# A change to a kernel

A Trainium2 kernel in raw Bass. Each change is traced through the code before it is run; then its result is given, and at the end why.

## The inputs

The reference program's inputs, by name, type and shape:

~~~text
x: float32 [32, 100, 256]
ctx_1024: float32 [32, 361, 256]
L0_xattn_Wq: float32 [256, 256]
L0_xattn_bq: float32 [256]
L0_xattn_Wk: float32 [256, 256]
L0_xattn_bk: float32 [256]
L0_xattn_Wv: float32 [256, 256]
L0_xattn_bv: float32 [256]
L0_xattn_gamma: float32 [256]
L0_xattn_beta: float32 [256]
L0_ffn_ln_g: float32 [256]
L0_ffn_ln_b: float32 [256]
L0_ffn_rW: float32 [256, 8]
L0_ffn_rb: float32 [8]
L0_ffn_W1: float32 [8, 256, 512]
L0_ffn_b1: float32 [8, 512]
L0_ffn_W2: float32 [8, 512, 256]
L0_ffn_b2: float32 [8, 256]
~~~

## The kernel

This version passes the check below. Parts that the changes do not touch are left out, as marked.

~~~python
import concourse.bass as bass
from concourse import mybir
from contextlib import ExitStack
FP32 = mybir.dt.float32
BF16 = mybir.dt.bfloat16
I32 = mybir.dt.int32
U32 = mybir.dt.uint32
ALU = mybir.AluOpType
ACT = mybir.ActivationFunctionType
AXIS = mybir.AxisListType
B, Q, D = 32, 100, 256
KEYS = 361
H, DH = 16, 16
E, HF = 8, 512
EPS = 1e-5
KT = 3
KPAD = KT * 128
LAST = KEYS - 2 * 128
PROD = [0, 0, 0, 1, 1, 2]
QPART = [0, 1, 2, 0, 1, 0]
ROWS = 16 * len(PROD)
MROWS = ROWS + 3
# ... lines 23 to 28 stand in the diff
class Batch:
    def __init__(self, turn, c):
        self.index = turn * 3 + c if c or isinstance(turn, int) else turn * 3
        self.slot = c % 3
        self.turn = turn + c // 3 if c // 3 else turn
        self.known = isinstance(turn, int)
    def valid(self):
        return not self.known or 0 <= self.index < B
class Tile:
    def __init__(self, turn, c):
        self.known = isinstance(turn, int)
        self.base, self.c = turn, c
        self.index = turn * 2 + c if c or self.known else turn * 2
        self.slot = c % 2
        self.turn = turn + c // 2 if c // 2 else turn
    def later(self, n):
        return Tile(self.base, self.c + n)
def after(eng, sem, value):
# ... lines 47 to 52 stand in the diff
    with eng.Fori(first, 10) as turn:
        for r in range(3):
            iteration(turn, r)
    for i in range(30, 35):
        iteration(0, i)
def build(nc, x, ctx_t, wq_t, bq, wk_t, bk, wv_t, bv, gamma, beta, ln_g, ln_b, rw, rb, w1, b1, w2, b2,
          ident_d, route_c, sum_c, kscr, qscr, zscr, zf_d, y_d, out):
    es = ExitStack()
    with es:
        def sem(name):
            return es.enter_context(nc.semaphore(name))
        def sb(stack, name, shape, dt=FP32):
            return stack.enter_context(nc.sbuf_tensor(name, shape, dt))
        def pb(stack, name, shape, dt=FP32):
            return stack.enter_context(nc.psum_tensor(name, shape, dt))
        x_all = sb(es, "x_all", [Q, B, D])
# ... lines 69 to 73 left out
        mean0 = sb(es, "mean0", [Q, B])
        rstd0 = sb(es, "rstd0", [Q, B])
        x_loaded = [sem(f"x_loaded{k}") for k in range(4)]
        const_loaded = sem("const_loaded")
        N_CONST = 13
        w1_loaded = sem("w1_loaded")
        x2_step = sem("x2_step")
# ... lines 81 to 85 left out
        att = ExitStack()
        with att:
            stats0 = sb(att, "stats0", [Q, B, 6])
            ln0 = [sb(att, f"ln0_{k}", [Q, B]) for k in range(4)]
            ct = sb(att, "ct", [128, 3, 2, KPAD])
            wq_s = sb(att, "wq_s", [128, 2, D])
            wk_s = sb(att, "wk_s", [128, 2, D])
            wv_s = sb(att, "wv_s", [128, 2, D])
            bq_s = sb(att, "bq_s", [128, 2])
            bk_s = sb(att, "bk_s", [128, 2])
            bv_s = sb(att, "bv_s", [128, D])
# ... lines 97 to 107 stand in the diff
            v_aug = sb(att, "v_aug", [128, 3, KT * H, 32])
            negmax = sb(att, "negmax", [Q, H])
            m_part = sb(att, "m_part", [H, 3, Q], BF16)
            m_rest = sb(att, "m_rest", [H, Q])
            p_t = sb(att, "p_t", [128, 4, 4 * Q])
            zt_s = sb(att, "zt_s", [128, G * Q])
            den = sb(att, "den", [Q, H])
            rden = sb(att, "rden", [Q, H])
            zn = sb(att, "zn", [Q, H, DH])
            z_in = sb(att, "z_in", [Q, 3, D])
# ... lines 118 to 123 stand in the diff
            rstd = sb(att, "rstd", [Q, 1])
            half = sb(att, "half", [Q, 1])
            zf_s = sb(att, "zf_s", [Q, 3, D])
            zft = sb(att, "zft", [128, 2 * Q])
            s_row = [pb(att, f"s_row{k}", [128, 512]) for k in range(2)]
            s_t = [pb(att, f"s_t{k}", [128, 512]) for k in range(2)]
            pj = [pb(att, f"pj{k}", [128, 512]) for k in range(2)]
            zt = pb(att, "zt", [128, 512])
            tr = pb(att, "tr", [128, 512])
            ctx_loaded = [sem(f"ctx_loaded{k}") for k in range(3)]
            k_stored = [sem(f"k_stored{k}") for k in range(3)]
# ... lines 135 to 140 left out
            d_ready, dt_done, dt_copied = sem("d_ready"), sem("dt_done"), sem("dt_copied")
            q_done, k_done, v_done = sem("q_done"), sem("k_done"), sem("v_done")
            qh_ready, qm_ready, kh_ready, km_ready = sem("qh_ready"), sem("qm_ready"), sem("kh_ready"), sem("km_ready")
            q_rest_ready, q_low_ready = sem("q_rest_ready"), sem("q_low_ready")
            k_rest_ready, k_low_ready = sem("k_rest_ready"), sem("k_low_ready")
            v_biased, v_neg_ready, v_ready = sem("v_biased"), sem("v_neg_ready"), sem("v_ready")
            s_row_done, max_done = sem("s_row_done"), sem("max_done")
            mt_done, m_step = sem("mt_done"), sem("m_step")
            s_t_done, exp_done, p_ready, pv_done = sem("s_t_done"), sem("exp_done"), sem("p_ready"), sem("pv_done")
            zt_copied, zrow_done, z_step, tail_step = sem("zt_copied"), sem("zrow_done"), sem("z_step"), sem("tail_step")
            zf_stored = [sem(f"zf_stored{k}") for k in range(3)]
# ... lines 152 to 159 stand in the diff
            def _(sp):
                sp.dma_start(ident[:], ident_d).then_inc(const_loaded, 16)
                sp.dma_start(wq_s[:], wq_t).then_inc(const_loaded, 16)
                sp.dma_start(wk_s[:], wk_t).then_inc(const_loaded, 16)
                sp.dma_start(wv_s[:], wv_t).then_inc(const_loaded, 16)
                sp.dma_start(bq_s[:], bq).then_inc(const_loaded, 16)
                sp.dma_start(bk_s[:], bk).then_inc(const_loaded, 16)
                sp.dma_start(bv_s[:], bv.unsqueeze(0).broadcast_to([128, D])).then_inc(const_loaded, 16)
                for dst, src in zip(row_c, (gamma, beta, ln_g, ln_b)):
                    sp.dma_start(dst[:], src.unsqueeze(0).broadcast_to([Q, D])).then_inc(const_loaded, 16)
                sp.dma_start(rw_s[:], rw.rearrange("(c p) e -> p c e", p=128)).then_inc(const_loaded, 16)
                sp.dma_start(rb_s[:], rb.unsqueeze(0).broadcast_to([Q, E])).then_inc(const_loaded, 16)
                xv = x.rearrange("b q d -> q b d")
                for k in range(4):
                    sp.dma_start(x_all[:, 8 * k:8 * k + 8, :], xv[:, 8 * k:8 * k + 8, :]).then_inc(x_loaded[k], 16)
                def iteration(turn, i):
                    a, m, d, f = (Batch(turn, i + k) for k in (2, 1, -1, -3))
                    if f.valid():
# ... lines 178 to 250 stand in the diff
                def project(b, item):
                    if item == 0:
                        pe.wait_ge(d_ready, b.index + 1)
                        after(pe, v_biased, 2 * b.index - 1)
                        for c in range(2):
                            last = nc.tensor.transpose(pj[0][:, c * Q:c * Q + Q], drow[:, c * 128:c * 128 + 128], ident[0:Q, 0:Q])
                        last.then_inc(dt_done, 1)
# ... lines 258 to 265 left out
                    elif item < 4:
# ... lines 267 to 271 left out
                        for c in range(2):
                            last = nc.tensor.matmul(pj[t][:, 0:KEYS], wk_s[:, c, t * 128:t * 128 + 128],
                                                    ct[:, b.slot, c, 0:KEYS], start=(c == 0), stop=(c == 1))
                        last.then_inc(k_done, 1)
                    else:
                        n = item - 4
                        pe.wait_ge(k_rest_ready, 2 * b.index + 1 + n)
                        for kt in ((0, 1), (2,))[n]:
                            for c in range(2):
                                last = nc.tensor.matmul(pj[n][:, kt % 2 * D:kt % 2 * D + D], ct[:, b.slot, c, kt * 128:kt * 128 + 128],
                                                        wv_s[:, c, :], start=(c == 0), stop=(c == 1))
# ... lines 283 to 305 stand in the diff
                    if g == 0:
                        pe.wait_ge(v_ready, b.index + 1)
                        after(pe, zt_copied, b.index)
                    pe.wait_ge(p_ready, NG * b.index + g + 1)
                    kt, grp = g % KT, g // KT
                    n = LAST if kt == KT - 1 else 128
                    for j in range(4):
# ... lines 313 to 330 stand in the diff
                def router(f):
                    pe.wait_ge(zft_copied, f.index + 1)
                    for c in range(2):
# ... lines 334 to 360 stand in the diff
                def copy_parts(a, item):
                    if item == 0:
                        act.wait_ge(dt_done, a.index + 1)
                        after(act, q_done, a.index)
# ... lines 365 to 407 stand in the diff
                v = nc.vector
                dve.wait_ge(x_loaded[0], 16)
                dve.wait_ge(x_loaded[1], 16)
                dve.wait_ge(x_loaded[2], 16)
                dve.wait_ge(x_loaded[3], 16)
                dve.wait_ge(const_loaded, 16 * N_CONST)
                with dve.Fori(0, B) as b:
                    v.bn_stats(stats0[:, b, :], x_all[:, b, :]).then_inc(stats0_done, 1)
# ... lines 416 to 430 left out
                def rsqrt(step, out_, var, a, b_):
                    step(v.tensor_scalar(a.bitcast(I32), var.bitcast(I32), 1, None, ALU.logical_shift_right))
                    step(v.tensor_scalar(out_.bitcast(I32), a.bitcast(I32), -1.0, float(MAGIC), ALU.mult, ALU.add))
                    for _ in range(3):
                        step(v.tensor_tensor(a, out_, out_, ALU.mult))
                        step(v.tensor_tensor(a, a, var, ALU.mult))
# ... lines 437 to 481 stand in the diff
                        after(dve, mt_done, b.index)
                    v.tensor_reduce(negmax[:, h:h + 1], s_row[h % 2][0:Q, 0:KEYS], AXIS.X, ALU.max, negate=True).then_inc(max_done, 1)
                def max_parts(b):
                    n = M_STEPS * b.index
                    dve.wait_ge(mt_done, b.index + 1)
                    p = Batch(b.turn, b.slot - 1) if not b.known else Batch(0, b.index - 1)
                    if p.valid():
                        dve.wait_ge(m_stacked[p.slot], 48 * p.turn + 48)
                    v.tensor_copy(m_part[:, 0], tr[0:H, 0:Q]).then_inc(m_step, 1)
                    dve.wait_ge(m_step, n + 1)
                    v.tensor_tensor(m_rest[:], tr[0:H, 0:Q], m_part[:, 0], ALU.subtract).then_inc(m_step, 1)
                    dve.wait_ge(m_step, n + 2)
                    v.tensor_copy(m_part[:, 1], m_rest[:]).then_inc(m_step, 1)
                    dve.wait_ge(m_step, n + 3)
# ... lines 496 to 502 stand in the diff
                    dve.wait_ge(zrow_done, b.index + 1)
                    v.tensor_scalar(den[:], heads[:, :, DH], TINY, None, ALU.max).then_inc(z_step, 1)
                    dve.wait_ge(z_step, n + 1)
                    v.reciprocal(rden[:], den[:]).then_inc(z_step, 1)
                    dve.wait_ge(z_step, n + 2)
                    p = Batch(b.turn, b.slot - 1) if not b.known else Batch(0, b.index - 1)
                    if p.valid():
                        dve.wait_ge(z_stored[p.slot], 16 * p.turn + 16)
                    v.tensor_tensor(zn[:], heads[:, :, 0:DH], rden[:].unsqueeze(2).broadcast_to([Q, H, DH]),
                                    ALU.mult).then_inc(z_step, 1)
                def tail(b, part):
                    n = TAIL * b.index + TAIL_AT[part]
                    k = [n]
                    def step(ins):
                        k[0] += 1
                        ins.then_inc(tail_step, 1)
                        dve.wait_ge(tail_step, k[0])
                    def statistics(src):
                        step(v.bn_stats(st6[:], src))
# ... lines 522 to 576 stand in the diff
            w2_s = sb(ffn, "w2_s", [128, 4, E, D])
            b1_s = sb(ffn, "b1_s", [128, E, HF])
            b2_s = sb(ffn, "b2_s", [128, E, D])
            cst = sb(ffn, "cst", [Q, E + B + 128 + B])
# ... lines 581 to 686 left out
                def step(k):
                    more = not k.known or k.index + 1 < NT
                    e = expert(k.later(1)) if more else None
                    if not k.known or k.index + 2 < NT:
                        rows_transposed(k.later(2))
                    if more:
                        up(k.later(1), e)
                    hidden_transposed(k)
                    if not k.known or k.index >= 1:
                        down(k.later(-1))
# ... lines 697 to 715 left out
                def step(k):
                    if not k.known or k.index + 2 < NT:
                        up(k.later(2))
                    act.wait_ge(ht_done, k.index + 1)
                    after(act, down_done, k.index - 1)
                    nc.scalar.activation(hidt[:, k.slot], p_ht[k.slot][:], ACT.Copy).then_inc(ht_copied, 1)
                    if not k.known or k.index + 1 < NT:
                        gelu(k.later(1))
# ... lines 724 to 743 left out
                def step(k):
                    if not k.known or k.index + 4 < NT:
                        gather(k.later(4))
                    if k.known and k.index == 0:
                        return
                    k = k.later(-1)
                    pool.wait_ge(y_ready, k.index + 1 if k.known else scatters[k.slot])
                    pool.reg_add(scatters[1 - k.slot], scatters[k.slot], 1)
                    pool.indirect_dma_start(y_d, bass.IndirectOffsetOnAxis(idx_s[:, k.slot:k.slot + 1], 0), ys[:, k.slot, :], None,
                                            bounds_check=2 * B * Q - 1, oob_is_err=False).then_inc(scattered[k.slot], 16)
# ... lines 754 to 761 left out
                def step(ins):
                    n[0] += 1
                    ins.then_inc(route_step, 1)
                    dve.wait_ge(route_step, n[0])
# ... lines 766 to 882 left out
        with end:
# ... lines 884 to 897 left out
            def _(act):
                for m in range(PARTS):
                    act.wait_ge(sum_step, 2 * W * (m + 1))
                    act.dma_start(ov[:, m * W:m * W + W], x_all[:, m * W:m * W + W]).then_inc(out_stored, 16)
                act.wait_ge(out_stored, 16 * PARTS)
            @blk.vector
            def _(dve):
                for m in range(PARTS):
                    dve.wait_ge(y_loaded[m], 32)
                    for c in range(2):
                        for j in range(W):
# ... lines 909 to 928 stand in the diff
        "w1": p["ffn_W1"], "b1": p["ffn_b1"], "w2": p["ffn_W2"], "b2": p["ffn_b2"],
        "ident_d": np.eye(128, dtype=np.float32),
        "route_c": np.concatenate([np.tile(np.concatenate([np.arange(E, 0, -1), 128 * np.arange(B), np.arange(128)]), (Q, 1)),
                                   1 + np.arange(B) * Q + np.arange(Q)[:, None]], 1).astype(np.float32),
        "sum_c": np.concatenate([np.triu(np.ones((Q, Q)), 1), np.ones((Q, Q))], 1).astype(np.float32),
# ... lines 934 to 941 stand in the diff
    args["out"] = nc.dram_tensor("out_x", [B, Q, D], FP32, kind="ExternalOutput").ap()
    build(nc, **args)
    r = run_bass_kernel_spmd(nc, [{"in_" + k: np.ascontiguousarray(a) for k, a in arrays.items()}], core_ids=[0])
    return r.results[0]["out_x"]
~~~

## The check

Each version is built for the chip and then run in the instruction-level simulator with its race detector on. The run must end, and the outputs must be finite and agree with the reference within bounds. A version can fail by a data race, a semaphore race, a deadlock, NaN or inf, wrong values, a read of memory that it has not written, or a refusal by the build. The simulator fills memory that was never written with NaN and refuses most reads of bytes that still belong to an earlier tile.

## Change 1, to the kernel above

~~~diff
--- before.py
+++ after.py
@@ -23,6 +23,7 @@
 G = 4
 NG = G * KT
 TINY = 1e-30
+SCORES_LAG, GUARD_LAG, VALUES_LAG = 4, 5, 7
 MAGIC = 0x5F3759DF
 NT = (2 * B * Q + E * 127) // 128
 CH = 16
@@ -47,6 +48,8 @@
     if isinstance(value, int) and value <= 0:
         return
     eng.wait_ge(sem, value)
+def lagging(turn, i, s, lag):
+    return Batch(turn, i + (s - lag) // NG), (s - lag) % NG
 def pipeline(eng, iteration, first=1):
     for i in range(-2, 3 * first):
         iteration(0, i)
@@ -97,11 +100,11 @@
             row_c = [sb(att, f"row_c{k}", [Q, D]) for k in range(4)]
             drow = sb(att, "drow", [Q, D])
             dt_s = sb(att, "dt_s", [128, 2, Q])
-            q_part = sb(att, "q_part", [128, 3, 2, Q], BF16)
+            q_part = sb(att, "q_part", [128, 2, 3, Q], BF16)
             q_rest = sb(att, "q_rest", [128, 2, Q])
-            k_part = sb(att, "k_part", [128, 3, 2, KEYS], BF16)
+            k_part = sb(att, "k_part", [128, 2, 3, KEYS], BF16)
             k_rest = sb(att, "k_rest", [128, 2, KEYS])
-            k_stack = sb(att, "k_stack", [128, 3, H, KPAD], BF16)
+            k_stack = sb(att, "k_stack", [128, 3, H, KEYS], BF16)
             q_stack = sb(att, "q_stack", [128, 3, H, Q], BF16)
             v_raw = sb(att, "v_raw", [128, KT * H, DH])
             v_neg = sb(att, "v_neg", [128, KT * H, DH])
@@ -118,6 +121,10 @@
             u = sb(att, "u", [Q, D])
             y = sb(att, "y", [Q, D])
             t1 = sb(att, "t1", [Q, D])
+            nb0 = sb(att, "nb0", [Q, B])
+            td = sb(att, "td", [Q, D])
+            xbeta = sb(att, "xbeta", [Q, D])
+            v_pos = sb(att, "v_pos", [128, KT * H, DH])
             st6 = sb(att, "st6", [Q, 6])
             mv = sb(att, "mv", [Q, 2])
             var = sb(att, "var", [Q, 1])
@@ -152,8 +159,12 @@
             norm_ready, rstd_ready, pool_step, zf_ready = sem("norm_ready"), sem("rstd_ready"), sem("pool_step"), sem("zf_ready")
             norm_ready_y, norm_ready_t = sem("norm_ready_y"), sem("norm_ready_t")
             POOL_STEPS = 3
+            nb0_ready, td_ready, xbeta_ready = sem("nb0_ready"), sem("td_ready"), sem("xbeta_ready")
             zft_done, zft_copied, logits_done, logits_ready = sem("zft_done"), sem("zft_copied"), sem("logits_done"), sem("logits_ready")
             M_STEPS = 4
+            ROW_SLOTS = [(2 * s, 2 * s + 1) for s in range(6)] + [(6 + s,) for s in range(6, 10)] + [(), ()]
+            PROJECT_SLOTS = (0, 1, 2, 3, 5, 7)
+            Q_LOADS, K_LOADS = 16 * 3, 16 * len(PROD)
             Z_STEPS = 3
             blk = att.enter_context(nc.Block())
             @blk.sync
@@ -178,73 +189,85 @@
                         sp.wait_ge(zf_ready, f.index + 1)
                         sp.dma_start(zf_d[f.index], zf_s[:, f.slot]).then_inc(zf_stored[f.slot], 16)
                     if a.valid():
+                        after(sp, v_done, 2 * (a.index - 1))
+                        sp.dma_start(ct[:, a.slot, :, 0:KEYS], ctx_t[a.index]).then_inc(ctx_loaded[a.slot], 16)
+                        sp.wait_ge(q_low_ready, a.index + 1)
+                        sp.dma_start(qscr[a.slot].rearrange("t s r h k -> (r h) t s k"), q_part[:]).then_inc(q_stored[a.slot], 16)
+                        sp.wait_ge(k_low_ready, a.index + 1)
+                        sp.dma_start(kscr[a.slot].rearrange("t s r h k -> (r h) t s k"), k_part[:]).then_inc(k_stored[a.slot], 16)
                         after(sp, s_t_done, NG * (a.index - 2))
-                        sp.dma_start(ct[:, a.slot, :, 0:KEYS], ctx_t[a.index]).then_inc(ctx_loaded[a.slot], 16)
+                        sp.wait_ge(q_stored[a.slot], 16 * a.turn + 16)
+                        row = 0
+                        for n in (3, 2, 1):
+                            dst = q_stack[16 * row:16 * (row + n), a.slot].rearrange("r (t h) k -> r t (h k)", t=2)
+                            sp.dma_start(dst, qscr[a.slot, :, 0:n].rearrange("t s r h k -> (s r) t (h k)")).then_inc(q_stacked[a.slot], 16)
+                            row += n
+                        sp.wait_ge(k_stored[a.slot], 16 * a.turn + 16)
+                        for g, s in enumerate(PROD):
+                            dst = k_stack[16 * g:16 * g + 16, a.slot].rearrange("r (t h) k -> r t (h k)", t=2)
+                            sp.dma_start(dst, kscr[a.slot, :, s].rearrange("t r h k -> r t (h k)")).then_inc(k_stacked[a.slot], 16)
                     if d.valid():
                         sp.wait_ge(z_step, Z_STEPS * d.index + Z_STEPS)
                         sp.dma_start(zscr[d.slot].rearrange("h q w -> q h w"), zn[:]).then_inc(z_stored[d.slot], 16)
-                    if a.valid():
-                        sp.wait_ge(q_low_ready, a.index + 1)
+                    if m.valid():
+                        sp.wait_ge(m_step, M_STEPS * m.index + M_STEPS)
                         for s in range(3):
-                            sp.dma_start(qscr[a.slot, s], q_part[:, s]).then_inc(q_stored[a.slot], 16)
-                        sp.wait_ge(k_low_ready, a.index + 1)
-                        for s in range(3):
-                            sp.dma_start(kscr[a.slot, s], k_part[:, s]).then_inc(k_stored[a.slot], 16)
+                            sp.dma_start(q_stack[ROWS + s:ROWS + s + 1, m.slot], m_part[:, s]).then_inc(m_stacked[m.slot], 16)
                     if d.valid():
                         sp.wait_ge(z_stored[d.slot], 16 * d.turn + 16)
                         rows = zscr[d.slot].rearrange("h q w -> (h q w)").rearrange("(r n) -> r n", n=D)
                         sp.dma_start(z_in[:, d.slot], rows).then_inc(z_loaded[d.slot], 16)
-                    if a.valid():
-                        sp.wait_ge(q_stored[a.slot], 48 * a.turn + 48)
-                        for g, s in enumerate(QPART):
-                            src = qscr[a.slot, s].rearrange("(h d) t k -> d t h k", d=DH)
-                            dst = q_stack[16 * g:16 * g + 16, a.slot].rearrange("d (t h) k -> d t h k", t=2)
-                            sp.dma_start(dst, src).then_inc(q_stacked[a.slot], 16)
-                        sp.wait_ge(k_stored[a.slot], 48 * a.turn + 48)
-                        for g, s in enumerate(PROD):
-                            src = kscr[a.slot, s].rearrange("(h d) t k -> d t h k", d=DH)
-                            dst = k_stack[16 * g:16 * g + 16, a.slot, :, 0:KEYS].rearrange("d (t h) k -> d t h k", t=2)
-                            sp.dma_start(dst, src).then_inc(k_stacked[a.slot], 16)
-                    if m.valid():
-                        sp.wait_ge(m_step, M_STEPS * m.index + M_STEPS)
-                        for s in range(3):
-                            sp.dma_start(q_stack[ROWS + s:ROWS + s + 1, m.slot], m_part[:, s]).then_inc(m_stacked[m.slot], 16)
-                sp.wait_ge(memsets, 5)
+                sp.wait_ge(memsets, 4)
                 pipeline(sp, iteration)
                 for k in range(3):
                     sp.wait_ge(zf_stored[k], 16 * len(range(k, B, 3)))
             @blk.gpsimd
             def _(pool):
-                for n, (dst, fill) in enumerate(((ct[:, :, :, KEYS:KPAD], 0.0), (k_stack[:, :, :, KEYS:KPAD], 0.0),
-                                                 (k_stack[ROWS:128, :, :, 0:KEYS], 1.0), (v_aug[:, :, :, DH:32], 0.0),
+                for n, (dst, fill) in enumerate(((ct[:, :, :, KEYS:KPAD], 0.0), (k_stack[ROWS:128], 1.0), (v_aug[:, :, :, DH:32], 0.0),
                                                  (v_aug[:, :, :, DH:DH + 1], 1.0))):
                     nc.gpsimd.memset(dst, fill).then_inc(memsets, 1)
                     pool.wait_ge(memsets, n + 1)
                 nc.gpsimd.memset(half[:], -0.5).then_inc(memsets, 1)
-                pool.wait_ge(memsets, 6)
+                pool.wait_ge(memsets, 5)
                 for e in range(E):
                     pool.dma_start(w1_s[:, :, e, :], w1[e].rearrange("(c p) f -> p c f", p=128)).then_inc(w1_loaded, 16)
+                for k in range(4):
+                    pool.wait_ge(x_loaded[k], 16)
+                pool.wait_ge(const_loaded, 16 * N_CONST)
                 g = nc.gpsimd
                 def iteration(turn, i):
-                    e = Batch(turn, i - 2)
-                    if not e.valid():
-                        return
-                    n = POOL_STEPS * e.index
-                    for k in range(3):
+                    a, e = Batch(turn, i + 2), Batch(turn, i - 2)
+                    def inverse_deviation(k):
                         pool.wait_ge(norm_ready, 3 * e.index + k + 1)
                         g.tensor_tensor(rstd[:], var[:], half[:], ALU.pow).then_inc(rstd_ready, 1)
-                        if k == 0:
-                            pool.wait_ge(norm_ready_y, e.index + 1)
-                            g.tensor_tensor(y[:], y[:], row_c[0][:], ALU.mult).then_inc(pool_step, 1)
-                            pool.wait_ge(pool_step, n + 1)
-                            g.tensor_tensor(y[:], y[:], row_c[1][:], ALU.add).then_inc(pool_step, 1)
-                        elif k == 2:
-                            pool.wait_ge(norm_ready_t, e.index + 1)
-                            g.tensor_tensor(t1[:], t1[:], row_c[2][:], ALU.mult).then_inc(pool_step, 1)
-                            pool.wait_ge(pool_step, n + 3)
-                            after(pool, zft_done, e.index - 2)
-                            after(pool, zf_stored[e.slot], 16 * e.turn)
-                            g.tensor_tensor(zf_s[:, e.slot], t1[:], row_c[3][:], ALU.add).then_inc(zf_ready, 1)
+                    if e.valid():
+                        inverse_deviation(0)
+                        g.tensor_tensor(xbeta[:], x_all[:, e.index, :], row_c[1][:], ALU.add).then_inc(xbeta_ready, 1)
+                        pool.wait_ge(norm_ready_y, e.index + 1)
+                        g.tensor_tensor(y[:], y[:], row_c[0][:], ALU.mult).then_inc(pool_step, 1)
+                        pool.wait_ge(xbeta_ready, e.index + 1)
+                        pool.wait_ge(pool_step, POOL_STEPS * e.index + 1)
+                        g.tensor_tensor(y[:], y[:], xbeta[:], ALU.add).then_inc(pool_step, 1)
+                    if a.valid():
+                        pool.wait_ge(qm_ready, a.index + 1)
+                        g.tensor_tensor(q_part[:, :, 2], q_rest[:], q_part[:, :, 1], ALU.subtract).then_inc(q_low_ready, 1)
+                        pool.wait_ge(km_ready, a.index + 1)
+                        g.tensor_tensor(k_part[:, :, 2], k_rest[:], k_part[:, :, 1], ALU.subtract).then_inc(k_low_ready, 1)
+                    if e.valid():
+                        inverse_deviation(1)
+                    if e.valid():
+                        inverse_deviation(2)
+                        g.tensor_tensor(x_all[:, e.index, :], y[:], u[:], ALU.add).then_inc(x2_step, 1)
+                        pool.wait_ge(norm_ready_t, e.index + 1)
+                        g.tensor_tensor(t1[:], t1[:], row_c[2][:], ALU.mult).then_inc(pool_step, 1)
+                        pool.wait_ge(pool_step, POOL_STEPS * e.index + 3)
+                        after(pool, zft_done, e.index - 2)
+                        after(pool, zf_stored[e.slot], 16 * e.turn)
+                        g.tensor_tensor(zf_s[:, e.slot], t1[:], row_c[3][:], ALU.add).then_inc(zf_ready, 1)
+                    if a.valid():
+                        after(pool, pv_done, NG * (a.index - 2))
+                        pool.wait_ge(v_neg_ready, 2 * a.index + 2)
+                        g.tensor_tensor(v_aug[:, a.slot, :, 0:DH], v_pos[:], v_neg[:], ALU.add).then_inc(v_ready, 1)
                 pipeline(pool, iteration, first=2)
             @blk.tensor
             def _(pe):
@@ -283,23 +306,27 @@
                         last.then_inc(v_done, 1)
                 def score_rows(b, h):
                     if h == 0:
-                        pe.wait_ge(q_stacked[b.slot], 96 * b.turn + 96)
-                        pe.wait_ge(k_stacked[b.slot], 96 * b.turn + 96)
+                        pe.wait_ge(q_stacked[b.slot], Q_LOADS * b.turn + Q_LOADS)
+                        pe.wait_ge(k_stacked[b.slot], K_LOADS * b.turn + K_LOADS)
                     after(pe, max_done, H * b.index + h - 1)
                     nc.tensor.matmul(s_row[h % 2][0:Q, 0:KEYS], q_stack[0:ROWS, b.slot, h, :],
                                      k_stack[0:ROWS, b.slot, h, 0:KEYS], start=True, stop=True).then_inc(s_row_done, 1)
-                def max_transposed(b):
+                def max_transposed(b, d):
                     pe.wait_ge(max_done, H * b.index + H)
-                    after(pe, z_step, Z_STEPS * (b.index - 1))
-                    after(pe, logits_ready, b.index - 3)
+                    if d.valid():
+                        pe.wait_ge(z_step, Z_STEPS * (d.index + 1))
+                    else:
+                        after(pe, m_step, M_STEPS * b.index)
                     nc.tensor.transpose(tr[0:H, 0:Q], negmax[:], ident[0:Q, 0:Q]).then_inc(mt_done, 1)
                 def scores(b, g):
                     if g == 0:
                         pe.wait_ge(m_stacked[b.slot], 48 * b.turn + 48)
                     after(pe, exp_done, NG * b.index + g - 1)
+                    kt = g % KT
+                    n = LAST if kt == KT - 1 else 128
                     for j in range(4):
-                        h, kt = 4 * (g // KT) + j, g % KT
-                        last = nc.tensor.matmul(s_t[g % 2][:, j * Q:j * Q + Q], k_stack[0:MROWS, b.slot, h, kt * 128:kt * 128 + 128],
+                        h = 4 * (g // KT) + j
+                        last = nc.tensor.matmul(s_t[g % 2][0:n, j * Q:j * Q + Q], k_stack[0:MROWS, b.slot, h, kt * 128:kt * 128 + n],
                                                 q_stack[0:MROWS, b.slot, h, :], start=True, stop=True)
                     last.then_inc(s_t_done, 1)
                 def values(b, g):
@@ -313,18 +340,23 @@
                         last = nc.tensor.matmul(zt[32 * j:32 * j + 32, grp * Q:grp * Q + Q], v_aug[0:n, b.slot, kt * H + 4 * grp + j, :],
                                                 p_t[0:n, g % 4, j * Q:j * Q + Q], start=(kt == 0), stop=(kt == KT - 1))
                     last.then_inc(pv_done, 1)
-                def z_rows(b):
-                    pe.wait_ge(zt_copied, b.index + 1)
-                    if not (b.known and b.index == B - 1):
-                        pe.wait_ge(m_step, M_STEPS * (b.index + 1) + M_STEPS)
-                    after(pe, logits_ready, b.index - 2)
+                def z_rows(d, c, f):
+                    pe.wait_ge(zt_copied, d.index + 1)
+                    if f.valid():
+                        pe.wait_ge(logits_ready, f.index + 1)
+                    else:
+                        pe.wait_ge(m_step, M_STEPS * (c.index + 1))
                     for grp in range(G):
                         last = nc.tensor.transpose(tr[0:Q, grp * 128:grp * 128 + 128], zt_s[:, grp * Q:grp * Q + Q], ident[:])
                     last.then_inc(zrow_done, 1)
-                def zf_transposed(f, d):
+                def zf_transposed(f, c, d):
                     pe.wait_ge(zf_ready, f.index + 1)
-                    after(pe, z_step, Z_STEPS * (d.index + 1) if d.valid() else Z_STEPS * B)
-                    after(pe, logits_ready, f.index)
+                    if c.valid():
+                        pe.wait_ge(m_step, M_STEPS * (c.index + 1))
+                    else:
+                        after(pe, z_step, Z_STEPS * min(d.index, B))
+                        after(pe, logits_ready, f.index)
+                        pe.wait_ge(m_step, M_STEPS * B)
                     for c in range(2):
                         last = nc.tensor.transpose(tr[:, c * Q:c * Q + Q], zf_s[:, f.slot, c * 128:c * 128 + 128], ident[0:Q, 0:Q])
                     last.then_inc(zft_done, 1)
@@ -334,27 +366,31 @@
                         last = nc.tensor.matmul(tr[0:Q, 256:256 + E], zft[:, c * Q:c * Q + Q], rw_s[:, c, :], start=(c == 0), stop=(c == 1))
                     last.then_inc(logits_done, 1)
                 pe.wait_ge(const_loaded, 16 * N_CONST)
-                pe.wait_ge(memsets, 5)
+                pe.wait_ge(memsets, 4)
                 def iteration(turn, i):
                     a, b, c, d, f = (Batch(turn, i + k) for k in (2, 1, 0, -1, -3))
-                    for s in range(NG + 2):
-                        if c.valid() and s < NG:
-                            scores(c, s)
-                        if c.valid() and s >= 2:
-                            values(c, s - 2)
-                        if b.valid() and s < 8:
-                            score_rows(b, 2 * s)
-                            score_rows(b, 2 * s + 1)
-                        if a.valid() and s < 6:
-                            project(a, s)
-                        if d.valid() and s == 2:
-                            z_rows(d)
-                        if f.valid() and s == 5:
-                            zf_transposed(f, d)
-                        if f.valid() and s == 7:
+                    for s in range(NG):
+                        n, g = lagging(turn, i, s, SCORES_LAG)
+                        if n.valid():
+                            scores(n, g)
+                        heads = ROW_SLOTS[s] if b.valid() else ()
+                        if heads:
+                            score_rows(b, heads[0])
+                        if a.valid() and s in PROJECT_SLOTS:
+                            project(a, PROJECT_SLOTS.index(s))
+                        if d.valid() and s == 8:
+                            z_rows(d, c, f)
+                        if f.valid() and s == 4:
+                            zf_transposed(f, c, d)
+                        if f.valid() and s == 6:
                             router(f)
+                        n, g = lagging(turn, i, s, VALUES_LAG)
+                        if n.valid():
+                            values(n, g)
+                        if len(heads) > 1:
+                            score_rows(b, heads[1])
                         if b.valid() and s == 10:
-                            max_transposed(b)
+                            max_transposed(b, d)
                 pipeline(pe, iteration)
             @blk.scalar
             def _(act):
@@ -365,43 +401,53 @@
                         nc.scalar.activation(dt_s[:, :, :].rearrange("p c k -> p (c k)"), pj[0][:, 0:2 * Q], ACT.Copy).then_inc(dt_copied, 1)
                     elif item == 1:
                         act.wait_ge(q_done, a.index + 1)
-                        before = Batch(a.turn if not a.known else 0, 0)
                         for t in range(2):
-                            nc.scalar.activation(q_part[:, 0, t, :], pj[1][:, t * Q:t * Q + Q], ACT.Identity,
+                            nc.scalar.activation(q_part[:, t, 0, :], pj[1][:, t * Q:t * Q + Q], ACT.Identity,
                                                  bias=bq_s[:, t:t + 1]).then_inc(qh_ready, 1)
                     elif item < 4:
                         t = item - 2
                         act.wait_ge(k_done, 2 * a.index + 1 + t)
-                        nc.scalar.activation(k_part[:, 0, t, :], pj[t][:, 0:KEYS], ACT.Identity,
+                        nc.scalar.activation(k_part[:, t, 0, :], pj[t][:, 0:KEYS], ACT.Identity,
                                              bias=bk_s[:, t:t + 1]).then_inc(kh_ready, 1)
                     elif item == 4:
                         act.wait_ge(q_rest_ready, 2 * a.index + 2)
-                        nc.scalar.activation(q_part[:, 1], q_rest[:], ACT.Copy).then_inc(qm_ready, 1)
+                        nc.scalar.activation(q_part[:, :, 1], q_rest[:], ACT.Copy).then_inc(qm_ready, 1)
                     elif item == 5:
                         act.wait_ge(k_rest_ready, 2 * a.index + 2)
-                        nc.scalar.activation(k_part[:, 1], k_rest[:], ACT.Copy).then_inc(km_ready, 1)
+                        nc.scalar.activation(k_part[:, :, 1], k_rest[:], ACT.Copy).then_inc(km_ready, 1)
+                def normalised(b, dst, ready):
+                    nc.scalar.activation(dst[:], x_all[:, b.index, :], ACT.Identity, bias=nb0[:, bass.ds(b.index, 1)],
+                                         scale=rstd0[:, bass.ds(b.index, 1)]).then_inc(ready, 1)
                 def exponentials(b, g):
                     act.wait_ge(s_t_done, NG * b.index + g + 1)
                     after(act, pv_done, NG * b.index + g - 3)
-                    nc.scalar.activation(p_t[:, g % 4, :], s_t[g % 2][:, 0:4 * Q], ACT.Exp).then_inc(exp_done, 1)
+                    n = LAST if g % KT == KT - 1 else 128
+                    nc.scalar.activation(p_t[0:n, g % 4, :], s_t[g % 2][0:n, 0:4 * Q], ACT.Exp).then_inc(exp_done, 1)
                 act.wait_ge(const_loaded, 16 * N_CONST)
+                act.wait_ge(nb0_ready, 1)
                 def iteration(turn, i):
-                    a, p, c, d, f = (Batch(turn, i + k) for k in (2, 1, 0, -1, -3))
-                    if d.valid():
-                        act.wait_ge(pv_done, NG * d.index + NG)
-                        after(act, zrow_done, d.index)
-                        nc.scalar.activation(zt_s[:], zt[:, 0:G * Q], ACT.Copy).then_inc(zt_copied, 1)
+                    a, p, d, f = (Batch(turn, i + k) for k in (2, 1, -1, -3))
                     for s in range(NG):
-                        if c.valid():
-                            exponentials(c, s)
+                        if a.valid() and s == 0:
+                            normalised(a, drow, d_ready)
+                        n, g = lagging(turn, i, s, SCORES_LAG)
+                        if n.valid():
+                            exponentials(n, g)
+                        if d.valid() and s == 6:
+                            act.wait_ge(pv_done, NG * d.index + NG)
+                            after(act, zrow_done, d.index)
+                            nc.scalar.activation(zt_s[:], zt[:, 0:G * Q], ACT.Copy).then_inc(zt_copied, 1)
                         if f.valid() and s == 5:
                             act.wait_ge(zft_done, f.index + 1)
                             nc.scalar.activation(zft[:], tr[:, 0:2 * Q], ACT.Copy).then_inc(zft_copied, 1)
-                        if a.valid() and s < 6:
+                        if a.valid():
                             if s == 1 and p.valid():
-                                act.wait_ge(q_stored[p.slot], 48 * p.turn + 48)
-                                act.wait_ge(k_stored[p.slot], 48 * p.turn + 48)
-                            copy_parts(a, s)
+                                act.wait_ge(q_stored[p.slot], 16 * p.turn + 16)
+                                act.wait_ge(k_stored[p.slot], 16 * p.turn + 16)
+                            for item in {0: (0,), 1: (1,), 2: (2, 4), 3: (3,), 4: (5,)}.get(s, ()):
+                                copy_parts(a, item)
+                        if d.valid() and s == 8:
+                            normalised(d, td, td_ready)
                 pipeline(act, iteration)
             @blk.vector
             def _(dve):
@@ -437,45 +483,34 @@
                         step(v.tensor_scalar(b_, a, -0.5, 1.5, ALU.mult, ALU.add))
                         step(v.tensor_tensor(out_, out_, b_, ALU.mult))
                 rsqrt(step0, rstd0[:], ln0[0][:], ln0[1][:], ln0[2][:])
+                v.scalar_tensor_tensor(nb0[:], mean0[:], -1.0, rstd0[:], ALU.mult, ALU.mult).then_inc(nb0_ready, 1)
                 def projections(a, item):
-                    if item == 0:
-                        after(dve, dt_done, a.index)
-                        v.tensor_scalar(drow[:], x_all[:, a.index, :], mean0[:, bass.ds(a.index, 1)], rstd0[:, bass.ds(a.index, 1)],
-                                        ALU.subtract, ALU.mult).then_inc(d_ready, 1)
-                    elif item == 1:
+                    if item == 1:
                         for t in range(2):
                             dve.wait_ge(qh_ready, 2 * a.index + 2)
                             after(dve, q_low_ready, a.index)
-                            v.scalar_tensor_tensor(q_rest[:, t], pj[1][:, t * Q:t * Q + Q], bq_s[:, t:t + 1], q_part[:, 0, t, :],
+                            v.scalar_tensor_tensor(q_rest[:, t], pj[1][:, t * Q:t * Q + Q], bq_s[:, t:t + 1], q_part[:, t, 0, :],
                                                    ALU.add, ALU.subtract).then_inc(q_rest_ready, 1)
                     elif item < 4:
                         t = item - 2
                         dve.wait_ge(kh_ready, 2 * a.index + 1 + t)
                         after(dve, k_low_ready, a.index)
-                        v.scalar_tensor_tensor(k_rest[:, t], pj[t][:, 0:KEYS], bk_s[:, t:t + 1], k_part[:, 0, t, :],
+                        v.scalar_tensor_tensor(k_rest[:, t], pj[t][:, 0:KEYS], bk_s[:, t:t + 1], k_part[:, t, 0, :],
                                                ALU.add, ALU.subtract).then_inc(k_rest_ready, 1)
                     elif item == 4:
                         dve.wait_ge(v_done, 2 * a.index + 1)
-                        after(dve, v_ready, a.index)
                         bias2 = bv_s[:, :].unsqueeze(1).broadcast_to([128, 2, D])
                         v.tensor_tensor(v_raw[:, 0:2 * H, :].rearrange("p (t h) d -> p t (h d)", t=2), pj[0][:, :].rearrange("p (t n) -> p t n", t=2),
                                         bias2, ALU.add).then_inc(v_biased, 1)
-                        dve.wait_ge(qm_ready, a.index + 1)
-                        v.tensor_tensor(q_part[:, 2], q_rest[:], q_part[:, 1], ALU.subtract).then_inc(q_low_ready, 1)
                     elif item == 5:
                         dve.wait_ge(v_done, 2 * a.index + 2)
                         v.tensor_tensor(v_raw[:, 2 * H:3 * H, :].rearrange("p h d -> p (h d)"), pj[1][:, 0:D],
                                         bv_s[:, :], ALU.add).then_inc(v_biased, 1)
-                        dve.wait_ge(km_ready, a.index + 1)
-                        v.tensor_tensor(k_part[:, 2], k_rest[:], k_part[:, 1], ALU.subtract).then_inc(k_low_ready, 1)
                     elif item == 6:
                         dve.wait_ge(v_biased, 2 * a.index + 2)
+                        after(dve, v_ready, a.index)
                         v.tensor_scalar(v_neg[:], v_raw[:], 0.0, None, ALU.min).then_inc(v_neg_ready, 1)
-                    elif item == 7:
-                        dve.wait_ge(v_neg_ready, a.index + 1)
-                        after(dve, pv_done, NG * (a.index - 2))
-                        v.scalar_tensor_tensor(v_aug[:, a.slot, :, 0:DH], v_raw[:], 0.0, v_neg[:],
-                                               ALU.max, ALU.add).then_inc(v_ready, 1)
+                        v.tensor_scalar(v_pos[:], v_raw[:], 0.0, None, ALU.max).then_inc(v_neg_ready, 1)
                 def row_max(b, h):
                     dve.wait_ge(s_row_done, H * b.index + h + 1)
                     if h == 0:
@@ -496,7 +531,8 @@
                     v.tensor_tensor(m_part[:, 2], m_rest[:], m_part[:, 1], ALU.subtract).then_inc(m_step, 1)
                 def guard(b, g):
                     dve.wait_ge(exp_done, NG * b.index + g + 1)
-                    v.tensor_scalar(p_t[:, g % 4, :], p_t[:, g % 4, :], 0.0, None, ALU.max).then_inc(p_ready, 1)
+                    n = LAST if g % KT == KT - 1 else 128
+                    v.tensor_scalar(p_t[0:n, g % 4, :], p_t[0:n, g % 4, :], 0.0, None, ALU.max).then_inc(p_ready, 1)
                 def z_normalised(b):
                     heads = tr[0:Q, :].rearrange("q (h w) -> q h w", w=32)
                     n = Z_STEPS * b.index
@@ -522,55 +558,55 @@
                         v.tensor_copy(var[:], st6[:, 1:2])
                         step(v.bn_aggr(mv[:], st6[:]))
                         v.tensor_scalar(var[:], mv[:, 1:2], EPS, None, ALU.add).then_inc(norm_ready, 1)
-                    xb = x_all[:, b.index, :]
                     if part == 0:
-                        after(dve, zf_ready, b.index)
-                        step(v.tensor_scalar(t1[:], xb, mean0[:, bass.ds(b.index, 1)], rstd0[:, bass.ds(b.index, 1)],
-                                             ALU.subtract, ALU.mult))
+                        dve.wait_ge(td_ready, b.index + 1)
                         dve.wait_ge(z_loaded[b.slot], 16 * b.turn + 16)
-                        step(v.tensor_tensor(u[:], z_in[:, b.slot, :], t1[:], ALU.add))
+                        after(dve, x2_step, b.index)
+                        after(dve, norm_ready_t, b.index)
+                        step(v.tensor_tensor(u[:], z_in[:, b.slot, :], td[:], ALU.add))
                         statistics(u[:])
                     elif part == 1:
                         dve.wait_ge(rstd_ready, 3 * b.index + 1)
                         v.tensor_scalar(y[:], u[:], mv[:, 0:1], rstd[:], ALU.subtract, ALU.mult).then_inc(norm_ready_y, 1)
                     elif part == 2:
                         dve.wait_ge(pool_step, POOL_STEPS * b.index + 2)
-                        step(v.tensor_tensor(y[:], y[:], xb, ALU.add))
                         statistics(y[:])
                     elif part == 3:
                         dve.wait_ge(rstd_ready, 3 * b.index + 2)
                         step(v.tensor_scalar(u[:], y[:], mv[:, 0:1], rstd[:], ALU.subtract, ALU.mult))
-                        v.tensor_tensor(xb, y[:], u[:], ALU.add).then_inc(x2_step, 1)
                         statistics(u[:])
                     elif part == 4:
                         dve.wait_ge(rstd_ready, 3 * b.index + 3)
+                        after(dve, zf_ready, b.index)
                         v.tensor_scalar(t1[:], u[:], mv[:, 0:1], rstd[:], ALU.subtract, ALU.mult).then_inc(norm_ready_t, 1)
-                    assert part == 4 or k[0] == TAIL * b.index + TAIL_AT[part + 1] if b.known else True
-                TAIL_AT = (0, 4, 4, 7, 10)
-                TAIL = 10
+                TAIL_AT = (0, 3, 3, 5, 8)
+                TAIL = 8
                 def add_logits(b):
                     dve.wait_ge(logits_done, b.index + 1)
                     v.tensor_tensor(logits[:, b.index, :], tr[0:Q, 256:256 + E], rb_s[:], ALU.add).then_inc(logits_ready, 1)
                 def iteration(turn, i):
-                    a, b, c, d, e, f = (Batch(turn, i + k) for k in (2, 1, 0, -1, -2, -3))
+                    a, b, d, e, f = (Batch(turn, i + k) for k in (2, 1, -1, -2, -3))
                     for s in range(NG):
-                        if a.valid() and s == 0:
-                            projections(a, 0)
-                        if c.valid():
-                            guard(c, s)
-                        if b.valid() and s < 8:
-                            row_max(b, 2 * s)
-                            row_max(b, 2 * s + 1)
-                        if a.valid() and 1 <= s < 8:
-                            projections(a, s)
+                        n, g = lagging(turn, i, s, GUARD_LAG)
+                        if n.valid():
+                            guard(n, g)
+                        heads = ROW_SLOTS[s] if b.valid() else ()
+                        if heads:
+                            row_max(b, heads[0])
+                        if a.valid():
+                            item = {1: 1, 2: 2, 3: 3, 6: 4, 8: 5, 9: 6}.get(s)
+                            if item:
+                                projections(a, item)
+                        if len(heads) > 1:
+                            row_max(b, heads[1])
+                        if e.valid() and s in TAIL_SLOTS:
+                            tail(e, TAIL_SLOTS.index(s))
+                        if f.valid() and s == 7:
+                            add_logits(f)
+                        if d.valid() and s == 9:
+                            z_normalised(d)
                         if b.valid() and s == 10:
                             max_parts(b)
-                        if d.valid() and s == 3:
-                            z_normalised(d)
-                        if e.valid() and s in TAIL_SLOTS:
-                            tail(e, TAIL_SLOTS.index(s))
-                        if f.valid() and s == 8:
-                            add_logits(f)
                 pipeline(dve, iteration)
         ffn = ExitStack()
         with ffn:
@@ -909,20 +945,21 @@
                             xb = x_all[:, m * W + j, :]
                             nc.vector.scalar_tensor_tensor(xb, y1[c][m][:, j, :], wt[:, c, m * W + j:m * W + j + 1], xb, ALU.mult, ALU.add).then_inc(sum_step, 1)
                         dve.wait_ge(sum_step, W * (2 * m + c + 1))
-TAIL_SLOTS = (0, 2, 5, 7, 9)
+TAIL_SLOTS = (1, 3, 6, 8, 10)
 def kernel(**inputs):
     import numpy as np
     import concourse.bacc as bacc
     from concourse.bass_utils import run_bass_kernel_spmd
     def lay(w):
         return np.ascontiguousarray(np.asarray(w).T.reshape(2, 128, D).transpose(1, 0, 2))
+    order = np.arange(D).reshape(2, 8, DH).transpose(0, 2, 1).reshape(-1)
     p = {k.replace("L0_", ""): np.asarray(v) for k, v in inputs.items()}
     ctx = p["ctx_1024"]
     arrays = {
         "x": p["x"],
         "ctx_t": np.ascontiguousarray(ctx.transpose(0, 2, 1).reshape(B, 2, 128, KEYS).transpose(0, 2, 1, 3)),
-        "wq_t": lay(p["xattn_Wq"]), "bq": p["xattn_bq"].reshape(2, 128).T,
-        "wk_t": lay(p["xattn_Wk"]), "bk": p["xattn_bk"].reshape(2, 128).T,
+        "wq_t": lay(p["xattn_Wq"][order]), "bq": p["xattn_bq"][order].reshape(2, 128).T,
+        "wk_t": lay(p["xattn_Wk"][order]), "bk": p["xattn_bk"][order].reshape(2, 128).T,
         "wv_t": lay(p["xattn_Wv"]), "bv": p["xattn_bv"],
         "gamma": p["xattn_gamma"], "beta": p["xattn_beta"],
         "ln_g": p["ffn_ln_g"], "ln_b": p["ffn_ln_b"], "rw": p["ffn_rW"], "rb": p["ffn_rb"],
@@ -934,8 +971,8 @@
     }
     nc = bacc.Bacc("TRN2", target_bir_lowering=False, num_devices=1)
     args = {k: nc.dram_tensor("in_" + k, a.shape, mybir.dt.from_np(a.dtype), kind="ExternalInput").ap() for k, a in arrays.items()}
-    args["kscr"] = nc.dram_tensor("kscr", [3, 3, 128, 2, KEYS], BF16, kind="Internal").ap()
-    args["qscr"] = nc.dram_tensor("qscr", [3, 3, 128, 2, Q], BF16, kind="Internal").ap()
+    args["kscr"] = nc.dram_tensor("kscr", [3, 2, 3, DH, 8, KEYS], BF16, kind="Internal").ap()
+    args["qscr"] = nc.dram_tensor("qscr", [3, 2, 3, DH, 8, Q], BF16, kind="Internal").ap()
     args["zscr"] = nc.dram_tensor("zscr", [3, H, Q, DH], FP32, kind="Internal").ap()
     args["zf_d"] = nc.dram_tensor("zf_d", [B, Q, D], FP32, kind="Internal").ap()
     args["y_d"] = nc.dram_tensor("y_d", [2 * B * Q, D], FP32, kind="Internal").ap()
~~~

### Trace

1. The hunks in order.
- Constants: adds `SCORES_LAG, GUARD_LAG, VALUES_LAG = 4, 5, 7`.
- `lagging` maps slot s of iteration i to a batch and a group.
- Buffers: q_part and k_part become [128, t, s, .], and k_stack shrinks to KEYS columns. nb0, td, xbeta and v_pos are new.
- Semaphores nb0_ready, td_ready and xbeta_ready are new, as are the slot tables and load counts.
- SP: new order, one q store and one k store, three q loads, six k loads, memsets 4.
- Pool: four fills plus half; takes the low parts, x+beta, x2 and the final v_aug add.
- PE: lagged scores and values, new waits on bank `tr`, 105-row last tile.
- ACT: writes drow and td, new slots.
- DVE: loses drow, low parts, x2 and the v_aug add; TAIL becomes 8.
- Host: Wq, Wk, bq and bk rows permuted; kscr and qscr reshaped.

2. Is the permutation consistent? `order` puts original row t*128+h*16+r at t*128+r*8+h. The store uses `"t s r h k -> (r h) t s k"`, so partition p is r*8+h. The load `"(s r) t (h k)"` puts r on the partition and t*8+h on the head axis. The q rows are 0..47 with s=0,1,2, then 48..79 with s=0,1, then 80..95 with s=0. That equals QPART = [0,1,2,0,1,0]. The k loads follow PROD. Three loads give 48 and six give 96, equal to Q_LOADS and K_LOADS. Biases use the same order. Values agree.

3. Is the narrow k_stack covered? The last tile has n = 105 and 256+105 = 361, inside KEYS. Scores write s_t[0:105], the exponential and guard touch p_t[0:105], and values read p_t[0:n]. Nothing reads rows 105..127 of that tile. Rows 96..98 come from `k_stack[ROWS:128]` filled with 1.0. Head rows start at multiples of 722 bytes; the Trainium skill on SBUF requires element-size alignment only, and 2 divides 722. The ct pad is still filled for the value projection. Fills 1 to 4 precede `sp.wait_ge(memsets, 4)` and the PE's wait; half is fifth, and Pool waits for 5.

4. Space: nb0 128, td 1024, xbeta 1024, v_pos 3072 add 5248 bytes; k_stack gives back 3*16*23*2 = 2208. Growth is about 3 KB. The printed large buffers (x_all 32768, k_stack 34656, v_aug 18432, ct 9216 and so on, w1_s 32768 if shaped as its DMA) total near 195 KB, far under about 208 KiB.

5. The lags. At PE slot s, scores take absolute group 12i+s-4 and values 12i+s-7; ACT exponentials take 12i+s-4; the guard takes 12i+s-5. Exponential G waits for PE slot s, and for pv_done >= G-3, which is values at PE slot s-1. That value waits for the guard at DVE slot s-3. The guard waits for ACT slot s-1. Scores wait for exp group G-2, ACT slot s-2. Row h=2s waits for maximum 2s-2 and h=2s+1 for 2s-1, both DVE slot s-1. Every edge points to an earlier slot, or to the same slot PE→ACT→DVE. Trips: i=-2 gives batch -3, invalid; i=0 starts group 0 at s=4; i=32 drains groups 8..11 at s=0..3 and values through s=6.

6. Projections. ACT s0 writes drow and PE s0 transposes. ACT s1 item 1 and DVE s1 item 1 follow. ACT s2 does item 2, then item 4, which needs q_rest from DVE s1. DVE item 3 at s3 feeds ACT item 5 at s4. PE items 4 and 5 at s5 and s7 wait for k_rest_ready 2b+1 and 2b+2. DVE items 4, 5 and 6 run at s6, s8 and s9. No back edge. The waits of items 1 to 3 on PE are left out and unchanged.

7. Could drow be overwritten early, since `after(dve, dt_done, a.index)` is gone? ACT's item 0 of the previous batch waited dt_done >= (a-1)+1 on ACT itself. Closed there.

8. Could td be overwritten while DVE reads it? ACT writes td(i-1) at s8 of iteration i; DVE reads td(i-2) at s1. For i=2..31, exponential (i,4) at ACT s8 first waits pv_done >= 12i+1. That needs guard (i,0) at DVE s5, after a tail step that was waited for. At i=32 no exponential runs at s8, but the zt copy at s6 waited pv_done 384, which needs guard (31,11) at DVE s4. Ordered on both.

9. Bank `tr`. PE order per iteration: zf_transposed s4, router s6, z_rows s8, max_transposed s10.
- zf_transposed waits m_step 4(c+1), the previous iteration's last reader, and max_transposed itself had waited for z_step.
- Router waits zft_copied.
- z_rows waits logits_ready f+1; for i=1,2 it waits m_step 4(c+1) instead.
- max_transposed waits z_step 3(d+1); at i=0 it waits m_step 4.
- Tail: i=32 waits z_step 93, batch 30's reads from i=31, and i=33 waits 96.
The bank never has two engines on it.

10. Tail counts. Part 0 takes 3 steps, part 2 takes 2, part 3 takes 3: `(0, 3, 3, 5, 8)` and 8. Pool steps are y multiply, y add, t1 multiply: 3. Part 0 waits x2_step b and norm_ready_t b before rewriting u, so Pool's `y[:], u[:]` read and the t1 read are over. Part 4 waits zf_ready b before t1. y is rewritten in part 1, later than that x2_step wait. xbeta is rewritten in the next iteration, after Pool met norm_ready waits that follow pool_step 2.

11. Pool order as a deadlock: iteration i needs DVE s1, s3, then ACT s2 and s4 for the low parts, then DVE s6, s8, s10, and v_neg_ready from s9. DVE s8 waits rstd_ready 3e+2, which needs only k parts of ACT s4. DVE s9 waits v_ready of Pool iteration i-1. No cycle.

12. v_raw lost its v_ready wait in item 4. Its last reader is v_pos on DVE at s9. Before item 4 of the next batch, row_max h=2 waits on a matmul that waited for max_done of h=0, a DVE instruction issued after v_pos. The Trainium skill on PSUM calls the VectorE queue strict FIFO; that h=0 increment comes from a completed later instruction. v_pos and v_neg are guarded by `after(dve, v_ready, a.index)`, and Pool waits 2a+2, both writes.

13. SP. The q store into qscr[a.slot] now precedes the s_t_done wait. Could it overrun the load of batch a-3 = i-1? The previous iteration waited m_step for batch i, whose maxima follow PE's q_stacked and k_stacked waits for i-1. Closed. Stack writes still follow s_t_done 12(a-2), met at PE s3. ct waits v_done 2(a-1), past batch a-3. The q_part rewrite waits q_stored 16*turn+16 on ACT s1; Pool's part follows through qm_ready. k is the same. DVE s1 needs z_loaded from SP iteration i-1, which needs DVE i-1 s10 only.

14. New operands: nb0 = -mean*rstd is written after the stepped rsqrt; ACT waits nb0_ready, which follows all x_loaded waits. Pool waits x_loaded and const_loaded. Pool's new operands are all SBUF. x_all[e] is written by Pool after DVE used td(e), hence after ACT's read; its own xbeta read was waited for.

15. Weighing: no fault found. The riskiest new access is ACT's unguarded td write at s8, closed by `after(act, pv_done, NG * b.index + g - 3)` and at i=32 by the zt copy's wait. Remaining doubt lies in the left-out PE project waits and in how strictly the detector treats v_raw. Forecast: the version passes.

Verdict before the run: it passes the check (chance of passing: 82 in 100).

### Result

The version passed the check.

## Why change 1 passed

A near version failed with a data race:

~~~text
RaceCondition: Single-core race (core 0)
WRITE(u) without proper synchronization with prior op READ(u) which is DVE instruction #1931, but this WRITE is only synchronized with DVE instructions through #1929.
Prior Instruction I-4686 : DVE TensorScalarPtr wait:S[zf_ready]>=29 out=[dt.float32@t1_set:[[256, 100], [1, 256]]] in=[dt.float32@u_set:[[256, 100], [1, 256]], dt.float32@mv_set:[[2, 100], [1, 1]], dt.float32@rstd_set:[[1, 100], [1, 1]]] op0=AluOpType.subtract reverse0=False op1=AluOpType.mult reverse1=False apply_transpose=False is_tensor_scalar_addr=False is_scalar_tensor_tensor=False is_tensor_tensor_scan=False negate_second_output=False  update:S[norm_ready_t]++1
[cut]
~~~

From that version to this one:

~~~diff
--- before.py
+++ after.py
@@ -563,4 +563,5 @@
                         dve.wait_ge(z_loaded[b.slot], 16 * b.turn + 16)
                         after(dve, x2_step, b.index)
+                        after(dve, norm_ready_t, b.index)
                         step(v.tensor_tensor(u[:], z_in[:, b.slot, :], td[:], ALU.add))
                         statistics(u[:])
~~~

The weakest place is `u` at the turn of a batch. Part 4 reads it into `t1` and increments `norm_ready_t`; part 0 of the next batch overwrites it. Before the change, `after(dve, zf_ready, b.index)` and a stepped `t1` write stood ahead of the `u` write. Now the `zf_ready` wait sits in part 4, and `after(dve, x2_step, b.index)` covers only Pool's read, which Pool issues before its `norm_ready_t` wait.

The line `after(dve, norm_ready_t, b.index)` orders the part 4 read. The near version lacks exactly that line. Its message names the pair: the DVE read of `u` that updates `norm_ready_t`, waiting `zf_ready` >= 29, so batch 29, and a later write of `u`, hence batch 30.

The batch number likely follows from `max_parts`. Up to iteration 30 its `m_step` waits come after part 4 and cover the read through later DVE completions. In iteration 31 b is 32 and invalid, so only guards lie between part 4 and the next part 0, and they wait on `exp_done`. The rule comes from the message: a same-engine overwrite on DVE needs a wait or an explicit drain that covers the earlier read. Whether a chip would corrupt `u` was not run.

The trace in hindsight. The forecast was right. Step 10 decided it: it names the `norm_ready_t` wait and the `t1` read of `u`, though it does not see that `max_parts` hides the need until iteration 32. Step 15 ranks the `td` write as riskiest instead. Step 13 is false in "needs DVE i-1 s10 only": before the z_in load, SP also waits for `z_step` and `z_stored`, for `v_done`, `q_low_ready`, `k_low_ready`, `s_t_done` and both stores when a is valid, and for `zf_ready` when f is valid. No cycle follows. Step 11 is too narrow in "needs only k parts of ACT s4": before Pool's second `rstd` it also waits for `qm_ready` and for the `norm_ready` of DVE s6, both from earlier slots, so its conclusion stands. The near 195 KB of step 4 rests partly on left-out buffers, and step 6 leaves the PE waits of items 1 to 3 unseen. The pass settles both for the checker, and its doubt over `v_raw`.

To carry over. When waits move between the parts of a software-pipelined tail, list every reader of each reused buffer, same-engine ones included, and test the drain iterations, where an unrelated stage that supplied the ordering has stopped.
